# A change to a kernel

A Trainium2 kernel in raw Bass. Each change is traced through the code before it is run; then its result is given, and at the end why.

## The inputs

The reference program's inputs, by name, type and shape:

~~~text
x: float32 [50000, 96]
src: int32 [50000]
dst: int32 [50000]
edge_attr_32: float32 [50000, 32]
L0_gnn_W: float32 [96, 96]
L0_gnn_b: float32 [96]
L1_gnn_W1_msg: float32 [96, 96]
L1_gnn_W1_edge: float32 [32, 96]
L1_gnn_W1_root: float32 [96, 96]
L1_gnn_b1: float32 [96]
L1_gnn_W2_msg: float32 [96, 96]
L1_gnn_W2_edge: float32 [32, 96]
L1_gnn_W2_root: float32 [96, 96]
L1_gnn_b2: float32 [96]
L2_gnn_W: float32 [96, 96]
L2_gnn_b: float32 [96]
L3_gnn_W: float32 [96, 96]
L3_gnn_att_src: float32 [96]
L3_gnn_att_dst: float32 [96]
L3_gnn_bias: float32 [96]
~~~

## The kernel

This version passes the check below. Parts that the changes do not touch are left out, as marked.

~~~python
import numpy as np
import concourse.bass as bass
from concourse import mybir
from contextlib import ExitStack
F32 = mybir.dt.float32
I32 = mybir.dt.int32
F16 = mybir.dt.float16
ALU = mybir.AluOpType
ACT = mybir.ActivationFunctionType
D = 96
DE = 32
Q = 8
# ... lines 13 to 23 left out
YW = D + 2
# ... lines 25 to 31 left out
LEAK = 0.01
# ... lines 33 to 47 left out
    first = c * Q if c < NCH else FIX
# ... lines 49 to 66 left out
    slot, first = STARTS[c] // Q % G.shape[1], STARTS[c] % Q
# ... lines 68 to 71 left out
    def __init__(self, k, name, slots, first=0):
        self.first = first
# ... lines 74 to 87 left out
def select_head(dve, k, F, tile, w):
    dve.tensor_scalar(F[:, 0, 0:w], F[:, 0, 0:w], k.head_early[:, 0:1], None, ALU.mult)
    dve.drain()
    for c in range(NCH - 1, NL):
        for q in range(width(c)):
            at = STARTS[c] + q
            dve.scalar_tensor_tensor(F[:, 0, 0:w], tile(c)[:, q, 0:w], k.dead[:, at:at + 1], F[:, 0, 0:w],
# ... lines 95 to 98 left out
def clear(sp, sems):
# ... lines 100 to 102 left out
    for first, last in zip(firsts, lasts):
        sp.sem_clear(range(first, last + 1))
def turn(pe, psum, tile_of, n, ident):
    for q in range(n):
        last = pe.transpose(psum[0:D, q * 128:(q + 1) * 128], tile_of(q), ident[:, :])
    return last
# ... lines 109 to 120 left out
def norm_stats(dve, tile_of, n, st, mv, u, done):
# ... lines 122 to 124 left out
    for q in range(n):
        last = dve.bn_aggr(mv[:, u, q, :], st[:, q, :])
    last.then_inc(done, 1)
# ... lines 128 to 130 left out
def norm_apply(act, tile_of, out_of, rstd, shift, u, n):
    for q in range(n):
        last = act.activation(out_of(q), tile_of(q), ACT.Identity, bias=shift[:, u, q:q + 1],
                              scale=rstd[:, u, q:q + 1])
    return last
def segment_kernel(nc, x, src_k, dst_ext, dst_before, starts, edge_k, W0, b0, W1m, W1e, W1r, b1, W2m, W2e, W2r, b2,
                   Wg, bg, Wa, att, ba, out):
    ctx = ExitStack()
    with ctx:
# ... lines 140 to 154 left out
        first, second, third, fourth, fifth = (ctx.enter_context(Stage(nc)) for _ in range(5))
        k.ident = sb("ident", [128, 128])
        k.before = sb("before", [128, 128])
# ... lines 158 to 168 left out
        k.lastok = sb("lastok", [128, K])
# ... lines 170 to 194 left out
def numbering(nc, k, stage, src_k, dst_ext, x, xraw):
    EXACT = 3
    ctx = ExitStack()
    with ctx:
# ... lines 199 to 206 left out
        last = sb("last", [128, K])
# ... lines 208 to 301 left out
        def _(dve):
# ... lines 303 to 308 left out
            dve.tensor_scalar(last[:, :], k.next_same[:, :], -1.0, 1.0, ALU.mult, ALU.add)
            dve.drain()
            dve.tensor_tensor_scan(upto[:, :], last[:, :], last[:, :], 0.0, ALU.add, ALU.max)\
               .then_inc(totals, 1)
            dve.drain()
            dve.tensor_tensor(lasts[:, :], upto[:, :], last[:, :], ALU.subtract)
            dve.tensor_copy(lasti[:, :], last[:, :])
# ... lines 316 to 324 left out
            dve.scalar_tensor_tensor(hi[:, :], hi[:, :], 1.0, last[:, :], ALU.add, ALU.mult)
# ... lines 326 to 410 left out
def entry(nc, k, stage, x, dst_before, starts, xs):
# ... lines 412 to 420 left out
    with ctx:
# ... lines 422 to 440 left out
        after = sb("after", [128, 128])
# ... lines 442 to 462 left out
        psS, psA, psB, psI, psC, psT = ps("psS"), ps("psA"), ps("psB"), ps("psI"), ps("psC"), ps("psT")
# ... lines 464 to 531 left out
        def _(dve):
# ... lines 533 to 559 left out
            dve.tensor_tensor(k.lastok[:, :], t[:, 0:K], k.dead[:, :], ALU.subtract)
# ... lines 561 to 663 left out
        def _(act):
            act.wait_ge(keyed, 1)
            for c in range(NHOT + 1):
# ... lines 667 to 677 left out
                if c < GROUPS:
                    act.wait_ge(src_turned, c + 1)
                    act.activation(turned_hi[:, c * HOT * 128:(c + 1) * HOT * 128], psT[:, :], ACT.Copy)\
# ... lines 681 to 693 left out
        def _(pe):
            for c in range(NHOT + 1):
                u, n = c % 2, hots(c)
                first, final = c == 0, c == NHOT
                if c < NHOT:
                    pe.wait_ge(s_hot, c + 1)
                    if c < GROUPS:
# ... lines 701 to 704 left out
                        for q in range(n):
                            turned = pe.matmul(psT[:, q * 128:(q + 1) * 128], hot_s_hi[:, u, q, :], ident_16[:, :],
# ... lines 707 to 732 left out
def layer0(nc, k, stage, old, x, xraw, xs, hist, t1, r1, W0, b0, Wm, Wr, b):
# ... lines 734 to 736 left out
    with ctx:
# ... lines 738 to 748 left out
        F = sb("F", [128, 1, YW])
# ... lines 750 to 758 left out
        N = psN[:, :].rearrange("p (q d) -> p q d", q=Q)
        P = psP[:, :].rearrange("p (b d) -> p b d", b=4)
# ... lines 761 to 775 left out
        joined = sem("joined")
# ... lines 777 to 785 left out
        tile = lambda c: place(G, c) if c < NL else F[:, :, :]
# ... lines 787 to 823 left out
        def _(pool):
# ... lines 825 to 844 left out
            pool.indirect_dma_start(F[:, 0, :], None, hist, bass.IndirectOffsetOnAxis(k.hrow[:, 0:1], 0))\
                .then_inc(headed, 16)
        @block.vector
        def _(dve):
# ... lines 849 to 871 left out
            def close():
                dve.wait_ge(headed, 16)
                select_head(dve, k, F, tile, ROW)
                dve.wait_ge(carried, 1)
                dve.tensor_tensor(F[:, 0, 0:ROW], F[:, 0, 0:ROW], sums, ALU.add).then_inc(chained, 1)
            def join(c):
# ... lines 878 to 892 left out
                if c < NL:
                    dve.tensor_tensor(v, v, k.lastok[:, span(c)], ALU.mult)
                    dve.drain()
                dve.wait_ge(mixed, c + 1)
                for q in range(n):
                    at = STARTS[c] + q
                    last = dve.scalar_tensor_tensor(k.O[:, at, :], N[:, q, 0:D], inv[:, c % 4, q:q + 1],
                                                    k.O[:, at, :], ALU.mult, ALU.add)
                last.then_inc(joined, 1)
# ... lines 902 to 925 left out
        def _(act):
            def count(c):
                act.wait_ge(chained, c + 1)
                if c >= 4:
                    act.wait_ge(joined, c - 3)
# ... lines 931 to 939 left out
            def copy(c, i, psum, to, turned, multiplied, copied):
# ... lines 941 to 945 left out
                act.activation(to[0:D, c % 2, lanes], psum[0:D, 0:len(part) * 128], ACT.Copy).then_inc(copied, 1)
            def take(c):
# ... lines 948 to 951 left out
                if width(c) > 1:
                    to = tr_out[:, u, :, :].rearrange("p (b q) d -> p b (q d)", b=4)
                    for a in range(0, width(c) // 2, 2):
                        z = min(a + 2, width(c) // 2)
                        last = act.activation(to[:, a:z, :], P[:, a:z, 0:4 * D], ACT.Copy)
                    last.then_inc(taken, 1)
# ... lines 958 to 961 left out
                for i in range(2):
                    if t >= 2 and i < len(parts(t - 2)):
                        copy(t - 2, i, psX, xT, turned_x, multiplied, copied_x)
                    if t < NL + 1 and i < len(parts(t)):
                        copy(t, i, psS, sT, turned_s, mixed, copied_s)
                if t < NL + 1:
                    count(t)
                if 1 <= t < NL + 2:
                    root(t - 1)
                    apply(t - 1)
                if t >= 2:
                    take(t - 2)
        @block.tensor
        def _(pe):
            pe.wait_ge(ready, 1)
            pe.wait_ge(weights, 80)
            def turn_half(c, i, psum, tile_of, copied, turned):
                part = parts(c)[i]
                if c + i:
                    pe.wait_ge(copied, fours(c) + i)
                turn(pe, psum, lambda q: tile_of(part[q]), len(part), k.ident).then_inc(turned, 1)
            def turn_s(c, i):
                pe.wait_ge(chained, c + 1)
                turn_half(c, i, psS, lambda q: tile(c)[:, q, 0:D], copied_s, turned_s)
            def turn_x(c, i):
                pe.wait_ge(normed, c + 1)
                turn_half(c, i, psX, lambda q: k.O[:, STARTS[c] + q, :], copied_x, turned_x)
            def mix(c):
                pe.wait_ge(copied_s, fours(c + 1))
                if c >= 1:
                    pe.wait_ge(joined, c)
                for q in range(width(c)):
                    last = pe.matmul(N[:, q, 0:D], sT[:, c % 2, q * 128:(q + 1) * 128], w0[:, :], start=True, stop=True)
                last.then_inc(mixed, 1)
            def multiply(c):
                pe.wait_ge(copied_x, fours(c + 1))
                if c >= 1:
                    pe.wait_ge(taken, c)
                for q in range(width(c)):
                    last = pe.matmul(P[:, q // 2, q % 2 * 2 * D:(q % 2 + 1) * 2 * D],
                                     xT[:, c % 2, q * 128:(q + 1) * 128], w[:, :], start=True, stop=True)
                last.then_inc(multiplied, 1)
            for t in range(LAST + 1):
                if t == NCH:
                    pe.wait_ge(chained, NL)
                    pe.matmul(sums, k.carry_from[:, :], tile(NL - 1)[:, width(NL - 1) - 1, 0:ROW],
                              start=True, stop=True).then_inc(carried, 1)
                for i in range(2):
                    if t >= 2 and i < len(parts(t - 2)):
                        turn_x(t - 2, i)
                    if t < NL + 1 and i < len(parts(t)):
                        turn_s(t, i)
                if t >= 2:
                    multiply(t - 2)
                if t < NL + 1:
                    mix(t)
def layer1(nc, k, stage, old, name, table, root_rows, hist, edge_k, We, to, node):
    first = name == "a"
    SLOTS = 4
    HELD = 3
    PACK = Q // 2
    ctx = ExitStack()
    with ctx:
        def sb(tag, shape, dt=F32):
            return ctx.enter_context(nc.sbuf_tensor(f"l1{name}_{tag}", shape, dt))
        def ps(tag, banks):
            return ctx.enter_context(nc.psum_tensor(f"l1{name}_{tag}", [128, banks * 512], F32))
        def sem(tag):
            return stage.sem(f"l1{name}_{tag}")
        we = sb("we", [PACK * DE, PACK * D])
        G = sb("G", [128, SLOTS, Q, D])
        F = sb("F", [128, 1, D])
        R = sb("R", [128, HELD, Q, D])
        edge = sb("edge", [PACK * DE, 2, 128])
        chain_in = sb("chain_in", [D, 128])
        chain_out = sb("chain_out", [D, 129])
        if first:
            w = sb("w", [D + 1, 2 * D])
            xT = sb("xT", [D + 1, Q * 128])
            t_out = sb("t_out", [128, 2, Q, D])
# ... lines 1042 to 1047 stand in the diff
            lg = sb("lg", [128, 2, Q])
            rstd = sb("rstd", [128, 2, Q])
            shift = sb("shift", [128, 2, Q])
            m, leaked = (ps(tag, 2)[:, :].rearrange("p (q d) -> p q d", q=Q)[:, :, 0:D] for tag in ("psM", "psL"))
            t_out = sb("t_out", [128, 2, Q, 2 * D])
        WAYS = 1 if first else 2
        psE = [ps(f"psE{u}", 2) for u in range(WAYS)]
        E = [half[:, :].rearrange("p (q d) -> p q d", q=Q) for half in psE]
        weights = sem("weights")
        blank = sem("blank")
        ready = sem("ready")
        gathered = Landed(k, f"l1{name}", SLOTS)
        kept = [sem(f"kept{s}") for s in range(SLOTS)]
        edge_in = [sem(f"edge_in{u}") for u in range(2)]
        rows_in = [sem(f"rows_in{s}") for s in range(HELD)]
        headed = k.sem(f"l1{name}_headed")
        edged = sem("edged")
        if first:
            added = sem("added")
        chained = sem("chained")
        linked = sem("linked")
        ends_turned = sem("ends_turned")
        ends_chained = sem("ends_chained")
        carried = sem("carried")
        joined = sem("joined")
        stored = [sem(f"stored{u}") for u in range(2)]
        if first:
            turned, copied, multiplied = sem("turned"), sem("copied"), sem("multiplied")
            taken_t, taken_r = sem("taken_t"), sem("taken_r")
        else:
            measured, rooted, factored, normed = sem("measured"), sem("rooted"), sem("factored"), sem("normed")
            relued, exped, weighted = sem("relued"), sem("exped"), sem("weighted")
        tile = lambda c: place(G, c) if c < NL else F[:, :, :]
        V = lambda c: E[STARTS[c] // Q % WAYS][:, STARTS[c] % Q:STARTS[c] % Q + width(c), 0:D]
        LAST = NL + 1
        block = ctx.enter_context(nc.Block())
        @block.sync
        def _(sp):
            clear(sp, old.sems)
            sp.wait_ge(blank, 1)
            for i in range(PACK):
                sp.dma_start(we[i * DE:(i + 1) * DE, i * D:(i + 1) * D], We).then_inc(weights, 16)
            if first:
                Wm, Wr, b = node
                sp.dma_start(w[0:D, 0:D], Wm).then_inc(weights, 16)
                sp.dma_start(w[0:D, D:2 * D], Wr).then_inc(weights, 16)
                sp.dma_start(w[D:D + 1, D:2 * D], b).then_inc(weights, 16)
            def load(c):
                for h in range(2) if c < NCH else []:
                    if c >= 1:
                        sp.wait_ge(edged, 2 * (c - 1) + h + 1)
                    sp.dma_start(edge[:, h, :], edge_k[c, h]).then_inc(edge_in[h], 16)
                if c >= HELD:
                    sp.wait_ge(turned if first else joined, c - HELD + 1)
                sp.dma_start(R[:, c % HELD, 0:width(c), :], part_of(root_rows, c)).then_inc(rows_in[c % HELD], 16)
            def store(c):
                u, n = c % 2, width(c)
                if first:
                    sp.wait_ge(taken_t, c + 1)
                    sp.dma_start(part_of(to[0], c), t_out[:, u, 0:n, :]).then_inc(stored[u], 16)
                    sp.wait_ge(taken_r, c + 1)
                    sp.dma_start(part_of(to[1], c), r_out[:, u, 0:n, :]).then_inc(stored[u], 16)
                else:
                    sp.wait_ge(weighted, c + 1)
                    sp.dma_start(part_of(to[0], c), t_out[:, u, 0:n, :]).then_inc(stored[u], 16)
            def keep(h):
                sp.wait_ge(chained, h + 1)
                sp.dma_start(sums_of(hist, h), tile(h)).then_inc(kept[STARTS[h] // Q % SLOTS], 16)
            load(0)
            for t in range(LAST + 1):
                if t < NCH:
                    load(t + 1)
                if t < NCH - 1:
                    keep(t)
                if t == NCH - 1:
                    load(NL - 1)
                if t == NCH:
                    load(NL)
                if t >= 1:
                    store(t - 1)
            for u in range(2):
                sp.wait_ge(stored[u], (32 if first else 16) * rounds(NL + 1, u, 2))
        @block.gpsimd
        def _(pool):
            for c in range(NL):
                s = c % SLOTS
                if SLOTS <= c < NCH:
                    pool.wait_ge(joined, c - SLOTS + 1)
                    pool.wait_ge(chained, c - SLOTS + 2)
                    pool.wait_ge(kept[s], 16 * (c // SLOTS))
                for q in range(width(c)):
                    at = STARTS[c] + q
                    pool.indirect_dma_start(tile(c)[:, q, :], None, table,
                                            bass.IndirectOffsetOnAxis(k.src[:, at:at + 1], 0))\
                        .then_inc(gathered.of(c), 16)
            for s in range(SLOTS):
                pool.wait_ge(kept[s], 16 * kept_before(s, SLOTS))
            pool.indirect_dma_start(F[:, 0, :], None, hist, bass.IndirectOffsetOnAxis(k.hrow[:, 0:1], 0))\
                .then_inc(headed, 16)
        @block.vector
        def _(dve):
            dve.memset(we[:, :], 0.0).then_inc(blank, 1)
            if first:
                dve.memset(w[D:D + 1, 0:D], 0.0)
                dve.memset(xT[D:D + 1, :], 1.0)
            dve.memset(chain_out[:, 0:1], 0.0).then_inc(ready, 1)
            def chain(c):
                S = tile(c)
                by = S if first else V(c)
                if first:
                    dve.wait_ge(gathered.of(c), gathered.by(c))
                dve.wait_ge(edged, fours(c + 1 if c < NCH else NL))
                if first:
                    dve.tensor_tensor(S, S, V(c), ALU.add).then_inc(added, 1)
                    dve.drain()
                else:
                    if c == 0:
                        dve.tensor_copy(S[:, 0, :], by[:, 0, :])
                    dve.drain()
                for q in range(width(c)):
                    at = STARTS[c] + q
                    if at:
                        if q and at > 1:
                            dve.wait_ge(linked, links(c, q - 1))
                        before = S[:, q - 1, :] if q else tile(c - 1)[:, width(c - 1) - 1, :]
                        done = dve.scalar_tensor_tensor(S[:, q, :], before, k.restart[:, at:at + 1], by[:, q, :],
                                                        ALU.add, ALU.max)
                        done.then_inc(linked if q < width(c) - 1 else chained, 1)
            def close():
                dve.wait_ge(headed, 16)
                select_head(dve, k, F, tile, D)
                dve.wait_ge(ends_turned, 1)
                dve.tensor_copy(chain_in[:, :], psE[0][0:D, 0:128])
                dve.drain()
                dve.tensor_tensor_scan(chain_out[:, 1:129], k.through[:, :], chain_in[:, :], 0.0, ALU.add, ALU.max)\
                   .then_inc(ends_chained, 1)
                dve.wait_ge(carried, 1)
                dve.scalar_tensor_tensor(F[:, 0, :], psE[0][:, 512:512 + D], k.no_carry[:, 0:1], F[:, 0, :],
                                         ALU.add, ALU.max)
                dve.drain()
            def join(c):
                n, s = width(c), c % HELD
# ... lines 1190 to 1209 stand in the diff
                    norm_stats(dve, lambda q: k.O[:, STARTS[c] + q, :], n, st, mv, c % 2, measured)
            def factors(c):
                dve.wait_ge(rooted, c + 1)
                norm_shift(dve, mv, rstd, shift, c % 2, width(c), factored)
            def weigh(c):
                u, n = c % 2, width(c)
                dve.wait_ge(exped, c + 1)
                dve.scalar_tensor_tensor(t_out[:, u, 0:n, D:2 * D], m[:, 0:n, :], MSG_EPS, t_out[:, u, 0:n, 0:D],
                                         ALU.add, ALU.mult).then_inc(weighted, 1)
            for t in range(LAST + 1):
                if t < NCH:
                    chain(t)
                if not first and t == NCH - 1:
                    for c in range(NCH, NL):
                        chain(c)
                if not first and t >= 1:
                    factors(t - 1)
                if not first and t >= NL:
                    weigh(t - 1)
                if t == NL:
                    close()
                if t < NL + 1:
                    join(t)
                if first and t == NCH - 1:
                    for c in range(NCH, NL):
                        chain(c)
                if not first and 1 <= t < NL:
                    weigh(t - 1)
        @block.scalar
        def _(act):
            if not first:
                act.preload_act_table_set("natural_log_exp_and_others")
            act.wait_ge(ready, 1)
            def copy(c):
                act.wait_ge(turned, c + 1)
                if c >= 1:
                    act.wait_ge(multiplied, c)
                act.activation(xT[0:D, 0:width(c) * 128], psT[0:D, 0:width(c) * 128], ACT.Copy).then_inc(copied, 1)
            def take(c):
                u, n = c % 2, width(c)
                act.wait_ge(multiplied, c + 1)
                if c >= 2:
                    act.wait_ge(stored[u], 32 * (c // 2))
                act.activation(t_out[:, u, 0:n, :], P[:, 0:n, 0:D], ACT.Copy).then_inc(taken_t, 1)
                act.activation(r_out[:, u, 0:n, :], P[:, 0:n, D:2 * D], ACT.Copy).then_inc(taken_r, 1)
            def root(c):
                u, n = c % 2, width(c)
                act.wait_ge(measured, c + 1)
                act.activation(lg[:, u, 0:n], mv[:, u, 0:n, 1], ACT.Ln, bias=k.eps[:, :])
                act.drain()
                act.activation(rstd[:, u, 0:n], lg[:, u, 0:n], ACT.Exp, scale=-0.5).then_inc(rooted, 1)
            def apply(c):
                u, n = c % 2, width(c)
                act.wait_ge(factored, c + 1)
                own = lambda q: k.O[:, STARTS[c] + q, :]
                norm_apply(act, own, own, rstd, shift, u, n).then_inc(normed, 1)
                act.drain()
                if c >= 1:
                    act.wait_ge(weighted, c)
                act.activation(m[:, 0:n, :], k.O[:, span(c), :], ACT.Relu).then_inc(relued, 1)
                act.drain()
                if c >= 2:
                    act.wait_ge(stored[u], 16 * (c // 2))
                act.activation(t_out[:, u, 0:n, 0:D], m[:, 0:n, :], ACT.Exp, bias=k.msg_eps[:, :]).then_inc(exped, 1)
            for t in range(LAST + 1):
                if first:
                    if t >= 1:
                        take(t - 1)
                    if t < NL + 1:
                        copy(t)
                elif t >= 1:
                    root(t - 1)
                    apply(t - 1)
        @block.tensor
        def _(pe):
            pe.wait_ge(weights, 16 * PACK + 48 if first else 16 * PACK)
            pe.wait_ge(ready, 1)
            def edges(c):
                if first:
                    if 1 <= c < NCH:
# ... lines 1290 to 1308 left out
            def turn_rows(c):
                pe.wait_ge(joined, c + 1)
                if c >= 1:
                    pe.wait_ge(copied, c)
                turn(pe, psT, lambda q: R[:, c % HELD, q, :], width(c), k.ident).then_inc(turned, 1)
            def multiply(c):
                pe.wait_ge(copied, c + 1)
                if c >= 1:
                    pe.wait_ge(taken_r, c)
                for q in range(width(c)):
                    last = pe.matmul(P[:, q, 0:2 * D], xT[:, q * 128:(q + 1) * 128], w[:, :], start=True, stop=True)
                last.then_inc(multiplied, 1)
# ... lines 1321 to 1330 left out
def layer2(nc, k, stage, old, table, hist, t4, Wg, bg, Wa, att, ba):
# ... lines 1332 to 1334 left out
    with ctx:
# ... lines 1336 to 1346 left out
        F = sb("F", [128, 1, W2])
# ... lines 1348 to 1357 left out
        psT, psX, psN, psP = ps("psT", 2), ps("psX", 2), ps("psN", 2), ps("psP", 2)
        N = psN[:, :].rearrange("p (q d) -> p q d", q=Q)
# ... lines 1360 to 1363 left out
        sums = psT[:, 512:512 + W2]
# ... lines 1365 to 1376 left out
        copied = sem("copied")
        inverted = sem("inverted")
        joined = sem("joined")
# ... lines 1380 to 1393 left out
        tile = lambda c: place(G, c) if c < NL else F[:, :, :]
# ... lines 1395 to 1417 left out
        def _(pool):
            for c in range(NL):
                s = c % SLOTS
                if SLOTS <= c < NCH:
                    pool.wait_ge(joined, c - SLOTS + 1)
# ... lines 1423 to 1431 left out
            pool.indirect_dma_start(F[:, 0, :], None, hist, bass.IndirectOffsetOnAxis(k.hrow[:, 0:1], 0))\
                .then_inc(headed, 16)
        @block.vector
        def _(dve):
# ... lines 1436 to 1439 left out
            dve.tensor_copy(waT[:, :], psT[0:D, 0:D]).then_inc(widened, 1)
# ... lines 1441 to 1455 left out
            def close():
                dve.wait_ge(carried, 1)
                dve.tensor_copy(carry[:, :], sums).then_inc(copied, 1)
                dve.wait_ge(headed, 16)
                select_head(dve, k, F, tile, W2)
                dve.tensor_tensor(F[:, 0, :], F[:, 0, :], carry[:, :], ALU.add).then_inc(chained, 1)
# ... lines 1462 to 1465 left out
            def join(c):
# ... lines 1467 to 1469 left out
                if c < NL:
                    for q in range(n):
                        at = STARTS[c] + q
                        last = dve.scalar_tensor_tensor(inv[:, u, q, :], inv[:, u, q, :], k.lastok[:, at:at + 1],
                                                        k.O[:, at, :], ALU.mult, ALU.add)
                else:
                    last = dve.tensor_tensor(v, v, k.O[:, span(c), :], ALU.add)
                last.then_inc(joined, 1)
# ... lines 1478 to 1509 left out
        def _(act):
# ... lines 1511 to 1519 left out
            def copy_v(c):
# ... lines 1521 to 1523 left out
                act.activation(vT[0:D, 0:width(c) * 128], psT[0:D, 0:width(c) * 128], ACT.Copy).then_inc(copied_v, 1)
# ... lines 1525 to 1539 left out
            def take(c):
# ... lines 1541 to 1545 left out
                for a, z, P in parts(n):
                    last = act.activation(t_out[:, u, a:z, :], P[:, 0:z - a, :], ACT.Copy)
                last.then_inc(taken, 1)
# ... lines 1549 to 1564 left out
        def _(pe):
            pe.wait_ge(weights, 80)
            pe.wait_ge(ready, 2)
            pe.transpose(psT[0:D, 0:D], w4[0:D, 0:D], k.ident[0:D, 0:D]).then_inc(set_up, 1)
# ... lines 1569 to 1571 left out
            def turn_v(c):
                pe.wait_ge(joined, c + 1)
                if c >= 1:
                    pe.wait_ge(copied_v, c)
                turn(pe, psT, lambda q: inv[:, c % 2, q, :], width(c), k.ident).then_inc(turned_v, 1)
            def mix(c):
# ... lines 1578 to 1580 left out
                for q in range(width(c)):
                    last = pe.matmul(N[:, q, 0:D], vT[:, q * 128:(q + 1) * 128], wg[:, :], start=True, stop=True)
                last.then_inc(mixed, 1)
# ... lines 1584 to 1588 left out
            def multiply(c):
# ... lines 1590 to 1592 left out
                for a, z, P in parts(width(c)):
                    for q in range(a, z):
                        last = pe.matmul(P[:, q - a, :], xT[:, q * 128:(q + 1) * 128], w4[:, :],
                                         start=True, stop=True)
                last.then_inc(multiplied, 1)
# ... lines 1598 to 1610 left out
def layer3(nc, k, stage, t4, hist, out):
# ... lines 1612 to 1615 left out
    with ctx:
# ... lines 1617 to 1623 left out
        F = sb("F", [128, 1, YW])
# ... lines 1625 to 1651 left out
        psB = ctx.enter_context(nc.psum_tensor("l3_psB", [128, 1024], F32))
# ... lines 1653 to 1668 left out
        copied = sem("copied")
# ... lines 1670 to 1672 left out
        joined = sem("joined")
# ... lines 1674 to 1680 left out
        tile = lambda c: place(G, c) if c < NL else F[:, :, :]
# ... lines 1682 to 1695 left out
        def _(pool):
            def gather(c):
                s = c % SLOTS
                if SLOTS <= c < NCH:
                    pool.wait_ge(joined, c - SLOTS + 1)
# ... lines 1701 to 1707 left out
            def head():
                for s in range(SLOTS):
                    pool.wait_ge(kept[s], 16 * kept_before(s, SLOTS))
                pool.indirect_dma_start(F[:, 0, :], None, hist, bass.IndirectOffsetOnAxis(k.hrow[:, 0:1], 0))\
# ... lines 1712 to 1730 left out
        def _(dve):
# ... lines 1732 to 1735 left out
            dve.tensor_tensor(to_score[:, :], k.own[:, 0:K, 1], k.lastok[:, :], ALU.mult)
            dve.tensor_scalar(not_last[:, :], k.lastok[:, :], -1.0, BIG, ALU.add, ALU.mult)
# ... lines 1738 to 1793 left out
            def close_score():
# ... lines 1795 to 1801 left out
                select_head(dve, k, F, tile, YW)
                dve.tensor_tensor(fixed_top[:, 1:2], fixed_top[:, 0:1], F[:, 0, TOP:TOP + 1], ALU.max)
                dve.drain()
                dve.tensor_scalar(fixed_top[:, 2:3], fixed_top[:, 1:2], -1.0, None, ALU.mult)
                dve.tensor_tensor(fixed_top[:, 3:4], F[:, 0, TOP:TOP + 1], fixed_top[:, 1:2], ALU.subtract)\
# ... lines 1807 to 1811 left out
            def close():
                dve.wait_ge(turned, 1)
                dve.tensor_copy(XT[:, :], psX[:, 0:128]).then_inc(copied, 1)
                dve.wait_ge(carried, 1)
                dve.wait_ge(exped, NL + 1)
                dve.scalar_tensor_tensor(F[:, 0, 0:W3], F[:, 0, 0:W3], diag[:, 0:1], psF[:, 0:W3],
# ... lines 1818 to 1832 left out
            def join(c):
# ... lines 1834 to 1843 left out
                dve.tensor_tensor(mine, neighbours[:, 0:n, :], mine, ALU.add).then_inc(joined, 1)
# ... lines 1845 to 1872 left out
        def _(act):
# ... lines 1874 to 1887 left out
            def tanh(c):
                u, n = c % 2, width(c)
                act.wait_ge(joined, c + 1)
# ... lines 1891 to 1913 left out
        def _(pe):
# ... lines 1915 to 1920 left out
            pe.wait_ge(copied, 1)
# ... lines 1922 to 1956 left out
~~~

## The check

Each version is built for the chip and then run in the instruction-level simulator with its race detector on. The run must end, and the outputs must be finite and agree with the reference within bounds. A version can fail by a data race, a semaphore race, a deadlock, NaN or inf, wrong values, a read of memory that it has not written, or a refusal by the build. The simulator fills memory that was never written with NaN and refuses most reads of bytes that still belong to an earlier tile. The race detector takes semaphore waits and drains, with what follows from them, as order. Queue order serves between TensorE's matmuls and transposes, except in the row-tile case below; on another engine it does not order a compute instruction's write after an earlier compute instruction's read, whatever the distance. It also counts as data races, when nothing orders them, two engines on one PSUM bank and 32-partition quadrant, reads included; two matmuls from different row tiles of one tiling mode into one bank and quadrant; and two Pool instructions in which different Q7 cores both read or both write the same 16 partitions, the cores being counted from each operand's start partition. A wait on an engine's compute instruction covers its earlier compute instructions. Most reads of SBUF or PSUM bytes last written under another tensor's name are refused, padding included.

## Change 1, to the kernel above

~~~diff
--- before.py
+++ after.py
@@ -1042,6 +1042,7 @@
             r_out = sb("r_out", [128, 2, Q, D])
             psT, psP = ps("psT", 2), ps("psP", 4)
             P = psP[:, :].rearrange("p (q d) -> p q d", q=Q)
+            leaked = psT[:, :].rearrange("p (q d) -> p q d", q=Q)[:, :, 0:D]
         else:
             st = sb("st", [128, Q, 6])
             mv = sb("mv", [128, 2, Q, 2])
@@ -1190,20 +1191,23 @@
                 r = R[:, s, 0:n, :]
                 dve.wait_ge(rows_in[s], 16 * (c // HELD + 1))
                 dve.drain()
+                if first and c >= 1:
+                    dve.wait_ge(copied, c)
+                v = leaked[:, 0:n, :]
                 if c < NL:
                     for q in range(n):
                         at = STARTS[c] + q
-                        last = dve.scalar_tensor_tensor(R[:, s, q, :], tile(c)[:, q, :], k.lastok[:, at:at + 1],
+                        last = dve.scalar_tensor_tensor(v[:, q, :], tile(c)[:, q, :], k.lastok[:, at:at + 1],
                                                         R[:, s, q, :], ALU.mult, ALU.add)
                 else:
-                    last = dve.tensor_tensor(r, F[:, :, :], r, ALU.add)
+                    last = dve.tensor_tensor(v, F[:, :, :], r, ALU.add)
+                if not first:
+                    last.then_inc(joined, 1)
                 dve.drain()
                 if first:
-                    for q in range(n):
-                        last = dve.scalar_tensor_tensor(r[:, q, :], r[:, q, :], LEAK, r[:, q, :], ALU.mult, ALU.max)
-                    last.then_inc(joined, 1)
+                    dve.scalar_tensor_tensor(r, v, LEAK, v, ALU.mult, ALU.max).then_inc(joined, 1)
                 else:
-                    dve.scalar_tensor_tensor(leaked[:, 0:n, :], r, LEAK, r, ALU.mult, ALU.max).then_inc(joined, 1)
+                    dve.scalar_tensor_tensor(v, v, LEAK, v, ALU.mult, ALU.max)
                     dve.drain()
                     dve.tensor_tensor(k.O[:, span(c), :], k.O[:, span(c), :], leaked[:, 0:n, :], ALU.add)
                     dve.drain()
~~~

### Trace

1. The diff, hunk by hunk.
- Hunk 1: in the `first` branch of `layer1`, `leaked` becomes a view of `psT`, shape [128, Q, D], in PSUM. In the other branch `leaked` is already a view of the PSUM tensor "psL".
- Hunk 2a: `join` gains `dve.wait_ge(copied, c)` for `first and c >= 1`, and `v = leaked[:, 0:n, :]`.
- Hunk 2b: the join sum is written to `v` (PSUM) instead of `R` (SBUF), for `c < NL` and for `c == NL`.
- Hunk 2c: for `not first`, the `joined` increment moves up to the last sum instruction.
- Hunk 2d: for `first`, the per-q leaky ReLU loop becomes one `dve.scalar_tensor_tensor(r, v, LEAK, v, ALU.mult, ALU.max)`. For `not first` it becomes `dve.scalar_tensor_tensor(v, v, LEAK, v, ALU.mult, ALU.max)`.

2. Layout of `leaked`. `ps("psT", 2)` is [128, 1024] F32. With q=8, d is 128, so tile q covers columns q*128 to q*128+95. Tiles 0 to 3 lie in the first bank and tiles 4 to 7 in the second. All 128 partitions are touched, so all four quadrants. No new space is taken. The writes are F32, a 4-byte dtype, which is legal for a VectorE write into PSUM.

3. Operands of the sums. `scalar_tensor_tensor(v[:, q, :], tile(c)[:, q, :], k.lastok[...], R[:, s, q, :], ...)` reads `G` and `R`, both SBUF, both starting at partition 0, and writes PSUM. `tensor_tensor(v, F[:, :, :], r, ALU.add)` reads `F` and `R` from SBUF. Neither has a PSUM input. Both are legal.

4. Operands of the leaky ReLU. Before the change both tensor inputs were `r`, a slice of `R = sb("R", ...)`, in SBUF. After it both tensor inputs are `v`. Is `v` in PSUM? For `first` it is a slice of `psT`, from `ps(...)`, which calls `nc.psum_tensor`. For `not first` it is a slice of "psL", from the same `ps`. So the first and the second tensor input are both PSUM operands. The Trainium skill, page "PSUM — Partial Sum Buffer", states that a VectorE instruction may take at most one tensor input from PSUM, and that with two the second is read as zeros without an error. The exceptions it names are pointer scalars and the match-value pairs. `LEAK` is an immediate, and the second `v` is a [128, n, 96] tensor stream, not a [P, 1] scalar. No exception covers this instruction. The printed passing code uses at most one PSUM input per instruction, for example `scalar_tensor_tensor(F[:, 0, :], psE[0][:, 512:512 + D], k.no_carry[:, 0:1], F[:, 0, :], ...)`. The new instruction breaks the operand rule at c = 0, in both calls of `layer1`.

5. What the values would be if it were emitted. The intended result is max(0.01·v, v). With the second input read as zeros it is max(0.01·v, 0). For v = 1.0 this gives 0.01 instead of 1.0, and for v = -1.0 it gives 0 instead of -0.01. The result is finite and far off. The instruction is one that the hardware rules do not allow, and the check lists such operands under refusal by the build, which comes before any simulation.

6. `psT` shared by VectorE, TensorE and ScalarE (`first`). Does the VectorE write in `join(c)` collide with `turn_rows(c-1)` or `copy(c-1)`? `copy(c-1)` does `act.wait_ge(turned, c)`, reads `psT`, and raises `copied` to c. `join(c)` now waits `copied >= c`. At c = 1 the wait is for 1, met by `copy(0)`, which followed `turn_rows(0)`. At c = 4 it is for 4, met by `copy(3)`. At c = NL it is for NL, met by `copy(NL-1)`. The next TensorE write, `turn_rows(c)`, waits `joined >= c + 1`, raised by the leaky ReLU, the last VectorE reader of `v`. `copy(c)` follows through `turned`. The bank is held by one engine at a time. At c = 0 no earlier access to this `psT` is printed. The lines of `edges(c)` and the TensorE loop are left out.

7. Can the new wait close a cycle? `copied >= c` needs `copy(c-1)`, which needs `turned >= c` and `multiplied >= c-1`. `turn_rows(c-1)` needs `joined >= c`, raised in `join(c-1)`, earlier on VectorE. `multiply(c-2)` needs `copied >= c-1` and `taken_r >= c-2`. On ScalarE the order is take(t-1), copy(t), and take(t-1) needs `multiplied >= t`. Each dependency points to a lower c. The issue order on TensorE is left out, so a stall behind an `edges` call is not decidable from the printed lines.

8. Same-engine order on `v`, `first`. The sum writes `v`, `dve.drain()` follows, then the leaky ReLU reads `v` and writes `r`. The write of `r` after its read by the sums is covered by that drain. The write of `v` in `join(c+1)` after the read in `join(c)` is covered by the `dve.drain()` after `wait_ge(rows_in[s], ...)`. Every byte of `v[:, 0:n, :]` is written under `psT` before it is read. `copy(c)` reads `psT[0:D, 0:width*128]`, fully rewritten by the transposes.

9. The earlier `joined` for `not first`. Who waits on it? `load(c)` waits `joined >= c - HELD + 1` before it overwrites `R[:, c % 3]`. At c = 3 that is 1, raised by the last sum of `join(0)`. That sum is now the last reader of `R` slot 0, since the leaky ReLU reads only `v`. The Pool wait `joined >= c - SLOTS + 1` guards `G`, whose last reader in `join` is the same sum. A wait on it covers the earlier q. The count stays one per c. The in-place leaky ReLU has a drain before it and a drain after it, ahead of the add into `k.O`, which has one PSUM input. This part holds.

10. Weighing. Steps 6 to 9 close on `dve.wait_ge(copied, c)`, `pe.wait_ge(joined, c + 1)` and the drains. The fault of step 4 is certain on every schedule: a VectorE instruction with two PSUM tensor inputs. It is met when the kernel is built, so the forecast is a refusal. If the build let it through, wrong values as in step 5 would be the next outcome.

Verdict before the run: the build refuses it (chance of passing: 6 in 100).

### Result

The version was refused by the build.

~~~text
AssertionError: scalar_tensor_tensor: in0 and in1 cannot both be in PSUM; an instruction reads at most one non-scalar input from PSUM (copy one to SBUF first)
  line 187, in segment_kernel: layer1(nc, k, third, second, "a", t1, r1, h1, edge_k, W1e, (t2, r2), (W2m, W2r, b2))
  line 1148, in layer1: @block.vector
  line 1236, in _: join(t)
  line 1208, in join: dve.scalar_tensor_tensor(r, v, LEAK, v, ALU.mult, ALU.max).then_inc(joined, 1)
~~~

## Trying a fix

Step 4 found it: line 1208, reached in layer "a" from `join(t)` at line 1236, gives `v` in `psT` as in0 and in1. The `not first` leaky ReLU has the same slip, but its early `joined` has released `R`, so only `first` may copy into `r`.

~~~diff
--- before.py
+++ after.py
@@ -1206,9 +1206,13 @@
                 dve.drain()
                 if first:
-                    dve.scalar_tensor_tensor(r, v, LEAK, v, ALU.mult, ALU.max).then_inc(joined, 1)
+                    dve.tensor_copy(r, v)
+                    dve.drain()
+                    dve.scalar_tensor_tensor(r, v, LEAK, r, ALU.mult, ALU.max).then_inc(joined, 1)
                 else:
-                    dve.scalar_tensor_tensor(v, v, LEAK, v, ALU.mult, ALU.max)
+                    dve.scalar_tensor_tensor(k.O[:, span(c), :], v, 0.0, k.O[:, span(c), :], ALU.max, ALU.add)
                     dve.drain()
-                    dve.tensor_tensor(k.O[:, span(c), :], k.O[:, span(c), :], leaked[:, 0:n, :], ALU.add)
+                    dve.tensor_scalar(v, v, -LEAK, 0.0, ALU.mult, ALU.max)
+                    dve.drain()
+                    dve.tensor_tensor(k.O[:, span(c), :], k.O[:, span(c), :], leaked[:, 0:n, :], ALU.subtract)
                     dve.drain()
                     norm_stats(dve, lambda q: k.O[:, STARTS[c] + q, :], n, st, mv, c % 2, measured)
~~~

Every patched instruction has at most one PSUM input. For `not first`, adding max(v, 0) and subtracting max(-0.01·v, 0) equals adding the leaky ReLU, and drains order the uses of `v` and `k.O`. No space or semaphore count is added, and `R` is untouched after the early `joined`. The remaining risk is the left-out TensorE order, where the wait on `copied` might stall; the printed dependencies all point backwards, so a pass is likely. Chance of passing: 87 in 100.

The patched version passed the check.

The run confirms that no instruction takes two PSUM tensors now and that the new drains suffice; the patched version was not run on a chip. The patch cures the fault in both branches and keeps the sum in PSUM and the early `joined`. It gives up the single-instruction leaky ReLU: two more instructions and two more drains in all. Raising `joined` after a copy into `r` would also mend `not first`, at the cost of the early release.

## Why change 1 failed

The rule is that a VectorE instruction reads at most one tensor input from PSUM. The Trainium skill, page "PSUM — Partial Sum Buffer", gives it, and the build enforces it here. In the kernel before the change both inputs of the leaky ReLU were `r`, in SBUF, which kept the instruction legal. The build refuses the failing version, so no program exists for it and nothing of it reaches a chip.

The trace in hindsight. The forecast of a refusal was right, and step 4 decided it. One clause of step 5 is false: the check names a refusal by the build as a way to fail, but it does not list which operands are refused; only the message shows that this one is. The refusal settles the doubt in step 10 about whether the build would let the instruction through; the values of step 5 were not run. The build stopped before the `not first` branch, which step 4 also names, and the patched version no longer has that form there.

Steps 6 and 7 rested in part on the left-out `edges` lines and TensorE loop. The patched version keeps `dve.wait_ge(copied, c)`, the `psT` view and the earlier `joined` of step 9, and ends without a race or deadlock in the simulator.

To carry over. When a change moves an intermediate from SBUF into PSUM, count the PSUM tensor inputs of every VectorE instruction that reads it. An instruction that names the same tile as in0 and in1, such as a fused leaky ReLU, then has two and is refused.
